# Start of the first expert: earlier first input load and W2 split, with the first-quarter work on ScalarE, VectorE and TensorE reordered

A Trainium2 kernel in raw Bass, reviewed for correctness before it was run.

## The reference

~~~python
import numpy as np
import jax
import jax.numpy as jnp
def _softmax(x, axis=-1):
    return jax.nn.softmax(x, axis=axis)
def _gelu(x):
    return jax.nn.gelu(x, approximate=True)
def _silu(x):
    return jax.nn.silu(x)
def _sigmoid(x):
    return jax.nn.sigmoid(x)
def _layernorm(x, axis=-1, eps=1e-05):
    m = jnp.mean(x, axis=axis, keepdims=True)
    v = jnp.var(x, axis=axis, keepdims=True)
    return (x - m) / jnp.sqrt(v + eps)
def _scatter_add(tgt, idx, src, axis=0):
    return tgt.at[idx].add(src)
def _segment_sum(src, seg, n):
    return jax.ops.segment_sum(src, seg, n)
kernel_name = 'mk_adaln_ffn_d1_seqx_r2_eb3615'
def setup_inputs(seed: int=0):
    np.random.seed(seed)
    _w = jnp.asarray
    def _rec_inputs():
        import jax
        import jax.numpy as jnp
        _rk = jax.random.key(seed)
        x = -0.0003929 + 0.9999 * jax.random.normal(jax.random.fold_in(_rk, 1), (4, 1024, 512), jnp.float32)
        _lenS = 1024 - jax.random.randint(jax.random.fold_in(_rk, 7), (4,), 0, max(1, 1024 // 4) + 1, jnp.int32)
        _lenS2 = 1024 - jax.random.randint(jax.random.fold_in(_rk, 8), (4,), 0, max(1, 1024 // 4) + 1, jnp.int32)
        itok_B_0_63 = jax.random.randint(jax.random.fold_in(_rk, 11), (4,), 0, 64, jnp.int32)
        return (x, itok_B_0_63)
    x, itok_B_0_63 = _rec_inputs()
    def _L0_cond_setup():
        import jax, jax.numpy as jnp
        import numpy as np
        NUM_CATEGORIES = 64
        INPUT_DIM = 512
        HIDDEN_DIM = 512
        B = 128
        S = 64
        key = jax.random.key(seed)
        kx, kc, kw = jax.random.split(key, 3)
        x = jax.random.normal(kx, (B, S, INPUT_DIM), dtype=jnp.float32)
        cat_ids = jax.random.randint(kc, (B,), 0, NUM_CATEGORIES, dtype=jnp.int32)
        W = 0.02 * jax.random.normal(kw, (NUM_CATEGORIES, INPUT_DIM, HIDDEN_DIM), dtype=jnp.float32)
        b = jnp.zeros((NUM_CATEGORIES, HIDDEN_DIM), dtype=jnp.float32)
        return {'x': x, 'cat_ids': cat_ids, 'W': W, 'b': b}
    _L0_cond_all = _L0_cond_setup()
    _L0_cond_in = {k: v for k, v in _L0_cond_all.items() if k in ('W', 'b')}
    del _L0_cond_all
    def _L0_ffn_setup():
        import math
        import jax, jax.numpy as jnp
        import numpy as np
        B, S, D, F, E = (8, 1024, 512, 2048, 8)
        CAPACITY_FACTOR = 1.0
        key = jax.random.key(seed)
        k1, k2, k3, k4 = jax.random.split(key, 4)
        x = jax.random.normal(k1, (B, S, D), dtype=jnp.float32)
        Wr = jax.random.normal(k2, (D, E), dtype=jnp.float32) * (1.0 / math.sqrt(D))
        W1 = jax.random.normal(k3, (E, D, F), dtype=jnp.float32) * (1.0 / math.sqrt(D))
        W2 = jax.random.normal(k4, (E, F, D), dtype=jnp.float32) * (1.0 / math.sqrt(F))
        return {'x': x, 'Wr': Wr, 'W1': W1, 'W2': W2}
    _L0_ffn_all = _L0_ffn_setup()
    _L0_ffn_in = {k: v for k, v in _L0_ffn_all.items() if k in ('Wr', 'W1', 'W2')}
    del _L0_ffn_all
    return {'x': x, 'itok_B_0_63': itok_B_0_63, 'L0_cond_W': _L0_cond_in['W'], 'L0_cond_b': _L0_cond_in['b'], 'L0_ffn_Wr': _L0_ffn_in['Wr'], 'L0_ffn_W1': _L0_ffn_in['W1'], 'L0_ffn_W2': _L0_ffn_in['W2']}
def reference(x, itok_B_0_63, L0_cond_W, L0_cond_b, L0_ffn_Wr, L0_ffn_W1, L0_ffn_W2):
    import jax
    import jax.numpy as jnp
    def _L0_cond_ref(x, cat_ids, W, b):
        import jax, jax.numpy as jnp
        import numpy as np
        NUM_CATEGORIES = 64
        INPUT_DIM = 512
        HIDDEN_DIM = 512
        B = 128
        S = 64
        selected_W = W[cat_ids]
        selected_b = b[cat_ids]
        out = jnp.einsum('bsd,bdh->bsh', x, selected_W) + selected_b[:, None, :]
        return out
    def _L0_ffn_ref(x, Wr, W1, W2):
        import math
        import jax, jax.numpy as jnp
        import numpy as np
        B, S, D, F, E = (8, 1024, 512, 2048, 8)
        CAPACITY_FACTOR = 1.0
        b, s, d = x.shape
        t = b * s
        cap = max(math.ceil(t * CAPACITY_FACTOR / E), 1)
        xf = x.reshape(t, d)
        probs = jax.nn.softmax(xf.astype(jnp.float32) @ Wr, axis=-1)
        eidx = jnp.argmax(probs, axis=-1)
        p_tok = jnp.take_along_axis(probs, eidx[:, None], axis=1)[:, 0]
        onehot = jax.nn.one_hot(eidx, E, dtype=jnp.int32)
        rank_all = jnp.cumsum(onehot, axis=0) - onehot
        rank = jnp.take_along_axis(rank_all, eidx[:, None], axis=1)[:, 0]
        keep = rank < cap
        slot = jnp.where(keep, rank, cap)
        dispatch = jnp.zeros((E, cap + 1), dtype=jnp.int32).at[eidx, slot].set(jnp.arange(t, dtype=jnp.int32))
        valid = jnp.zeros((E, cap + 1), dtype=bool).at[eidx, slot].set(keep)
        dispatch = dispatch[:, :cap]
        valid = valid[:, :cap]
        xe = xf[dispatch]
        h = jnp.maximum(jnp.einsum('ecd,edf->ecf', xe, W1), 0.0)
        ye = jnp.einsum('ecf,efd->ecd', h, W2)
        pe = p_tok[dispatch]
        ye = ye * (pe * valid.astype(ye.dtype))[:, :, None]
        y = jnp.zeros((t, d), dtype=x.dtype).at[dispatch.reshape(-1)].add(ye.reshape(E * cap, d).astype(x.dtype))
        return y.reshape(b, s, d)
    x = x + _L0_ffn_ref(_L0_cond_ref(x, itok_B_0_63, L0_cond_W, L0_cond_b), L0_ffn_Wr, L0_ffn_W1, L0_ffn_W2)
    return x
_drawn_inputs = setup_inputs
def setup_inputs(seed=0):
    import zlib
    import numpy as np
    out = dict(_drawn_inputs(seed))
    spreads = {'L0_cond_b': (0.0, 0.1)}
    factors = {}
    for name, (base, spread) in spreads.items():
        noise = np.random.default_rng([zlib.crc32(name.encode()), seed]).standard_normal(out[name].shape)
        drawn = base * np.exp(spread * noise) if base else spread * noise
        out[name] = jnp.asarray(drawn.astype(out[name].dtype))
    for name, factor in factors.items():
        out[name] = (out[name] * factor).astype(out[name].dtype)
    return out
~~~

## The kernel before

This version passed the check below.

Parts that the change does not touch are left out, as marked.

~~~python
import concourse.bass as bass
from concourse import mybir
from contextlib import ExitStack
def moe_kernel(nc, x, x_t, cat, cond_w, cond_wt, cond_b, cond_br, w_r, w_1, w_2, out, h_rows):
    f32, f32r = mybir.dt.float32, mybir.dt.float32r
    bf16, f16, u32 = mybir.dt.bfloat16, mybir.dt.float16, mybir.dt.uint32
    ALU = mybir.AluOpType
    ACTF = mybir.ActivationFunctionType
    AX = mybir.AxisListType
    P = 128
    TOKENS, D = x.shape
    E = w_r.shape[1]
    F = w_1.shape[2]
    CATS = cond_w.shape[0]
    BATCH = cat.shape[1]
    CAP = TOKENS // E
    DK = D // P
    CH = 512
    TPC = CH // P
    NCH = TOKENS // CH
    NT = TOKENS // P
    CPB = NCH // BATCH
    SB = CAP // P
    FT = F // P
    QF = CH // P
    QN = F // CH
    HB = 2 * QF
    HI, LO = 0, 1
    TPB = TPC * CPB
    G = 32
    M_TURN = [4, 8, 13, 18]
    M_SUM = [5, 10, 13, 18]
    ROUTE = [6, 11, 15, 20]
    CHOOSE = [8, 13, 18, 23]
    PLACE = [10, 15, 20, 25]
    FILL = [13, 18, 23, 27]
    SPLIT_X = [None, None, (3, 4), (6, 7), (12, 14), (16, 17), (21, 22), (22, 24)]
    SPLIT_W = [None, (4, 4, 5, 5), (11, 11, 12, 13), (16, 17, 18, 19)]
    KEEP_FIRST = 12
    LATE = 4
    EARLY = TOKENS - LATE * P
    BY_TILE = NT - 2 * TPC
    SPLIT_W1 = {NT - 9: 0, NT - 8: 3}
    FIRST_ORDER = (0, 3)
    NEXT_ORDER = (1, 0, 2, 3)
    TW = CH // 2
# ... lines 47 to 49 left out
    GROUPS = (2, 2, 2, 1)
    P1, P2, P3, P4 = (A11, B11), (A12, B21), (S4, B22), (A22, T4)
    P5, P6, P7 = (S1, T1), (S2, T2), (S3, T3)
    EVENTS = 10
    P5A, P5B, P6A, P2B, P7A, P3A, P7B, P3B, P4A, P4B = range(1, EVENTS + 1)
    FIRST_EVENTS = HB // 2
    Q = 4
    SKIP = 2 * TOKENS
    HALF = TOKENS // 2
    LOWER = 8192.0
    G = 32
    NG = CAP // G
    NQ = P // G
    ctx = ExitStack()
    with ctx:
        def sb(name, shape, dt):
            return ctx.enter_context(nc.sbuf_tensor(name, shape, dt))
        def sem(name):
            return ctx.enter_context(nc.semaphore(name))
        stage = sb("stage", [P, 4, DK, CH], f32)
        with nc.sbuf_tensor("x_more", [P, 2, DK, CH], f32) as x_more:
# ... lines 71 to 74 left out
        with nc.sbuf_tensor("early_rows", [P, SB, D], f32) as early_rows, \
                nc.sbuf_tensor("late_rest", [P, LATE, D], f32) as late_rest:
            pass
        w2s = sb("w2_split", [P, 2, 2, DK, CH], f32r)
        with nc.sbuf_tensor("xt_first", [P, 2, DK, CH], f32), \
                nc.sbuf_tensor("late_parts", [P, 3, LATE, D], bf16) as late_parts:
            pass
        with nc.sbuf_tensor("w1_sums", [P, 4, 2, TW], f32) as w1_sums, \
                nc.sbuf_tensor("x_split0", [P, 2, GROUPS[0], 2, TW], f32r) as x_split0, \
                nc.sbuf_tensor("x_split1", [P, 2, GROUPS[1], 2, TW], f32r) as x_split1, \
                nc.sbuf_tensor("x_split2", [P, 2, GROUPS[2], 2, TW], f32r) as x_split2, \
                nc.sbuf_tensor("h_first", [P, QF, 2, CH], f32), \
                nc.sbuf_tensor("first_x_sums", [P, 4, 2, TW], f32) as first_x_sums, \
                nc.sbuf_tensor("first_b12", [P, 2, 2, TW], f32r) as first_b12:
# ... lines 89 to 95 left out
        with nc.sbuf_tensor("turned", [P, DK, CH], f32) as turned:
# ... lines 97 to 147 left out
        y_ps = ctx.enter_context(nc.psum_tensor("y_ps", [P, SB, D], f32))
        acc_ps = ctx.enter_context(nc.psum_tensor("acc_ps", [P, 2, CH], f32))
        tp_ps = ctx.enter_context(nc.psum_tensor("tp_ps", [P, 2, CH], f32))
# ... lines 151 to 155 left out
        LEFT, RIGHT = slice(0, TW), slice(TW, CH)
# ... lines 157 to 242 left out
        A_LOADS = [BATCH, BATCH - 1, 1, 2]
# ... lines 244 to 249 left out
        def w1_sum(n):
            return w1_sums[:, n, :, :]
        def w1_raw(fh, kh, slot):
            return stage[:, slot, 2 * kh:2 * kh + 2, fh * TW:(fh + 1) * TW]
        def w1_group(grp, slot):
# ... lines 255 to 258 left out
            return w1_sums[:, 2 * (grp - 1):2 * grp, :, :].rearrange("p b k n -> p (b k) n")
        def x_raw(kh, th):
            return turned[:, 2 * kh:2 * kh + 2, th * TW:(th + 1) * TW]
        def x_group(grp):
# ... lines 263 to 266 left out
            return x_sums[:, 2 * (grp - 1):2 * grp, :, :].rearrange("p b k n -> p (b k) n")
        def split_part(tiles, grp, part):
            return tiles[grp][:, part, :, :, :].rearrange("p b k n -> p (b k) n")
        def first_a21(part):
            return w1s[A21[0]][:, part, A21[1], :, :]
        def first_x(block, part):
            return first_b12[:, part, :, :] if block == B12 else xes[block[0]][:, part, block[1], :, :]
        def steps(i, u, per):
            return i * (QN * per) + u * per
        def since(i, u, per):
            return steps(i, u - 1, per)
        def event(i, u, n):
            return steps(i, u, EVENTS) + (FIRST_EVENTS - EVENTS) + n
        x_v = x.rearrange("(e t p) d -> p e t d", p=P, t=BATCH)
        h_v = h_rows.rearrange("(c t p) d -> p c t d", p=P, t=TPC)
        block = ctx.enter_context(nc.Block(no_gpsimd_drain=True))
        @block.sync
        def _(sp):
            def load_w1(e, q, slot):
                sp.dma_start(stage[:, slot, :, :],
                             w1_v[:, bass.ds(e, 1), :, q * CH:(q + 1) * CH].rearrange("p o k f -> p (o k) f")
                             ).then_inc(s_stage[slot], 16)
            def load_w2(n, slot):
                sp.dma_start(stage[:, 2 + slot, :, :],
                             w2_v[:, bass.ds(n, 1), :, :].rearrange("p o k d -> p (o k) d")
                             ).then_inc(s_stage[2 + slot], 16)
            sp.dma_start(cat_sb[0:1, :], cat).then_inc(s_cat, 16)
            sp.wait_ge(s_cat, 16)
            def load_cat(b):
                return sp.value_load(cat_sb[0:1, b:b + 1])
            cats = [load_cat(0)]
            def cond_view(b):
                return cond_w[bass.ds(cats[b], 1), :, :].rearrange("o (k p) h -> p (o k) h", p=P)
            for k in range(DK):
                if k >= 1:
                    sp.dma_start(stage[:, 2, k, :], xt_v[:, k, 0:CH]).then_inc(s_x0[k], 16)
                sp.dma_start(stage[:, 1, k, :], cond_view(0)[:, k, :]).then_inc(s_w0[k], 16)
            def load_cond_wt(b):
                sp.dma_start(stage[:, 0, :, :], cond_wt[bass.ds(cats[b], 1), :, :].rearrange(
                    "o (p k) d -> p (o k) d", p=P)).then_inc(s_stage[0], 16)
            def load_xt(c):
                sp.dma_start(x_in[c % 4], xt_v[:, :, c * CH:(c + 1) * CH]).then_inc(s_xin[c % 4], 16)
            def load_bias_rows(b):
                sp.dma_start(b_rows[:, b, :], cond_br[bass.ds(cats[b], 1), :].to_broadcast([P, D])
                             ).then_inc(s_brow[b], 16)
            load_xt(1)
            load_bias_rows(0)
            load_cond_wt(0)
            cats += [load_cat(b) for b in range(1, BATCH)]
            sp.wait_ge(s_wr0, 1)
            sp.dma_start(wr32[:, :, 0:E], w_r.rearrange("(p k) e -> p k e", p=P)).then_inc(s_const, 16)
            for b in range(BATCH):
                sp.dma_start(b_col[:, b, :], cond_b[bass.ds(cats[b], 1), :].rearrange("o (p k) -> p (o k)", p=P)
                             ).then_inc(s_const, 16)
# ... lines 321 to 325 left out
            sp.wait_ge(s_wlo, DK)
            sp.dma_start(stage[:, 1, :, :], cond_view(1)).then_inc(s_stage[1], 16)
            load_xt(3)
            sp.wait_ge(s_turn, 1)
            load_cond_wt(1)
            load_bias_rows(1)
            def load_cond(b):
                sp.wait_ge(s_wlo, DK * b)
                sp.dma_start(stage[:, 1, :, :], cond_view(b)).then_inc(s_stage[1], 16)
                load_bias_rows(b)
            load_next_xt(4)
# ... lines 337 to 347 left out
            load_w2(0, 0)
            sp.wait_ge(s_turn, BATCH)
            load_w1(0, 0, 0)
            sp.wait_ge(s_wlo, DK * BATCH)
            load_w1(0, 1, 1)
            sp.wait_ge(s_xlo, DK + 2 * (NCH - 3))
            sp.wait_ge(s_lt, NCH - 2)
            load_w2(1, 1)
            for n in range(BY_TILE, NT):
                c, t = n // TPC, n % TPC
                sp.wait_ge(s_accf, n + 1)
                sp.dma_start(h_v[:, c, t, :], rows[:, c % 2, t, :]).then_inc(s_hmid if n < NT - LATE else s_hlast, 16)
            def load_x_rows(e):
                sp.dma_start(b_rows[:, :, :], x_v[:, bass.ds(e, 1), :, :].rearrange("p o t d -> p (o t) d")
                             ).then_inc(s_xrow, 16)
            def next_w1(i, u):
                sp.wait_ge(s_w1lo, steps(i, u + 2, len(GROUPS)))
                load_w1(i + (u + 3) // QN, (u + 3) % QN, (u + 3) % 2)
            def next_w2(i, u):
                sp.wait_ge(s_w2lo, steps(i, u + 1, 2))
                load_w2(i * QN + u + 2, u % 2)
            for s in range(SB):
                sp.wait_ge(s_hg[s], 16)
            sp.wait_ge(s_w1lo, len(GROUPS))
            load_w1(0, 2, 0)
            sp.wait_ge(s_accf, NT)
            load_x_rows(0)
            with sp.Fori(0, E - 1) as i:
                for u in range(QN):
                    next_w1(i, u)
                    next_w2(i, u)
                sp.wait_ge(s_drop, i * (16 * BATCH) + 16 * BATCH)
                load_x_rows(i + 1)
            next_w1(E - 1, 0)
# ... lines 382 to 384 left out
        def _(pool):
# ... lines 386 to 491 left out
            for e in range(E):
                for q in range(QN):
# ... lines 494 to 496 left out
                    if q == 0 and e >= 1:
                        if e + 1 < E:
                            pool.wait_ge(s_xelo, len(GROUPS) * e + 1)
                            gather_quarters(e + 1, 0)
                        for s in range(SB - 1):
# ... lines 502 to 516 left out
            pool.wait_ge(s_put, 16 * SB * E)
            pool.wait_ge(s_drop, 16 * BATCH * E)
        @block.scalar
        def _(act):
            def split_xt(c, h):
                act.wait_ge(s_xin[c % 4], 16 * (c // 4 + (c % 4 > 0)))
                if c >= 4:
                    act.wait_ge(s_acc, TPC * (c - 3))
                ks = slice(2 * h, 2 * h + 2)
                nc.scalar.activation(xts[:, c % 4, HI, ks, :], x_in[c % 4][:, ks, :], ACTF.Copy
                                     ).then_inc(s_xhi, 1)
            def split_first(k):
                act.wait_ge(s_x0[k], 16)
                nc.scalar.activation(xts[:, 0, HI, k, :], stage[:, 2, k, :], ACTF.Copy).then_inc(s_xhi, 1)
            def split_cond(b, k):
                if b == 0:
# ... lines 533 to 535 left out
                if b >= 2:
                    act.wait_ge(s_acc, TPC * CPB * (b - 1))
                cols = slice(0, CH // 2 if (b, k) == (0, 0) else CH)
                nc.scalar.activation(w2s[:, b % 2, HI, k, cols], stage[:, 1, k, cols], ACTF.Copy
# ... lines 540 to 545 left out
            def copy_logits(b):
                act.wait_ge(s_mcopy, b + 1)
                act.wait_ge(s_lt, CPB * (b + 1))
                nc.scalar.activation(logits_t[:, :, :].rearrange("p c n -> p (c n)"), logits_ps, ACTF.Identity,
                                     bias=bias_g[:, b:b + 1]).then_inc(s_ltc, 1)
            def copy_slots():
                act.wait_ge(s_tab, BATCH)
                nc.scalar.activation(slots[:, :], slots_ps, ACTF.Copy).then_inc(s_slots, 1)
            def exps(b):
                act.wait_ge(s_diff, b + 1)
                nc.scalar.activation(expo[:, :, :], diff[:, :, :], ACTF.Exp).then_inc(s_exp, 1)
            def split_w1(i, u, grp):
                slot = (u + 1) % 2
                act.wait_ge(s_stage[slot], steps(i, 0, 8) + 16 * (A_LOADS[slot] + (u + 1) // 2 + 1))
                if grp in (1, 2):
                    act.wait_ge(s_comb, since(i, u + 1, 4) + 2 * grp)
                nc.scalar.activation(split_part(w1s, grp, HI), w1_group(grp, slot), ACTF.Copy
                                     ).then_inc(s_w1hi, 1)
            def split_w2(i, u, half):
                slot = u % 2
                act.wait_ge(s_stage[2 + slot], steps(i, 0, 8) + 16 * (A_LOADS[2 + slot] + u // 2 + 1))
                ks = slice(2 * half, 2 * half + 2)
                nc.scalar.activation(w2s[:, slot, HI, ks, :], stage[:, 2 + slot, ks, :], ACTF.Copy
                                     ).then_inc(s_w2hi, 1)
            act.dma_start(stage[:, 2, 0, :], xt_v[:, 0, 0:CH]).then_inc(s_x0[0], 16)
            for k in range(DK):
                split_first(k)
# ... lines 573 to 579 left out
                    copy_logits(ROUTE.index(n))
                if n in CHOOSE:
                    exps(CHOOSE.index(n))
                for c in range(2, NCH):
                    for h in range(2):
                        if SPLIT_X[c][h] == n:
                            split_xt(c, h)
                for b in range(1, BATCH):
                    for k in range(DK):
                        if SPLIT_W[b][k] == n:
                            split_cond(b, k)
                if n == FILL[-1]:
                    copy_slots()
                if n in SPLIT_W1:
                    if SPLIT_W1[n] == 3:
                        act.wait_ge(s_lt, NCH)
                        act.wait_ge(s_xlo, DK + 2 * (NCH - 1))
                    split_w1(0, -1, SPLIT_W1[n])
            nc.scalar.activation(first_a21(HI), w1_raw(1, 0, 0), ACTF.Copy).then_inc(s_w1hi, 2)
            def late_first(i):
                act.wait_ge(s_accf, NT - LATE + i + 1)
                nc.scalar.activation(late_parts[:, 0, i, :], rows[:, 1, TPC - LATE + i, :], ACTF.Copy
                                     ).then_inc(s_part[0], 1)
            def late_second(i):
                act.wait_ge(s_rest, i + 1)
                nc.scalar.activation(late_parts[:, 1, i, :], late_rest[:, i, :], ACTF.Copy
                                     ).then_inc(s_part[1], 1)
            for i in range(LATE):
                late_first(i)
                late_second(i)
            def first_hi(block, source):
                nc.scalar.activation(first_x(block, HI), source, ACTF.Copy).then_inc(s_x0hi, 1)
            def copy_first(i, u, pair):
                act.wait_ge(s_accf, steps(i, u, QF) + NT - 1 + pair)
                nc.scalar.activation(upper(u)[pair][:, LEFT], lower(u)[pair][:, LEFT], ACTF.Copy).then_inc(s_copied, 1)
            def hold_fifth(i, u, pair):
                if u > 1:
                    act.wait_ge(s_add, since(i, u, 4) - 1 + pair)
                nc.scalar.activation(held[pair], lower(u)[pair][:, RIGHT], ACTF.Copy).then_inc(s_copied, 1)
            def relu(i, u, tile):
                nc.scalar.activation(hts[:, (u % 2) * QF + tile, HI, :], (upper(u) + lower(u))[tile], ACTF.Relu).then_inc(s_hhi, 1)
            def split_x(i, grp):
                act.wait_ge(s_tp, steps(i, 0, 1) + 2 * DK)
                if grp in (1, 2):
                    act.wait_ge(s_tcomb, steps(i, 0, 1) + 2 * grp)
                act.wait_ge(s_prod, event(i, QN - 1, (P2B, P2B, P4B, P3B)[grp]))
                nc.scalar.activation(split_part(xes, grp, HI), x_group(grp), ACTF.Copy).then_inc(s_xehi, 1)
            def relus_and_w1(i, u, more):
                new = more and u == QN - 1
                if more:
                    act.wait_ge(s_prod, event(i, u, P2B))
                    split_w1(i, u, 0)
                    split_w1(i, u, 1)
                act.wait_ge(s_prod, event(i, u, P3A))
                relu(i, u, 0)
                act.wait_ge(s_prod, event(i, u, P3B))
                relu(i, u, 1)
                if new:
                    split_x(i, 0)
                    split_x(i, 1)
                elif more and u > 1:
                    split_w1(i, u, 2)
                act.wait_ge(s_prod, event(i, u, P4A))
                relu(i, u, 2)
                act.wait_ge(s_prod, event(i, u, P4B))
                relu(i, u, 3)
                if new or u == 1:
                    split_w1(i, u, 2)
                if more:
                    split_w1(i, u, 3)
                if new:
                    split_x(i, 2)
                    split_x(i, 3)
            act.wait_ge(s_tp, 2)
            first_hi(B11, y_ps[:, 0:2, LEFT])
            nc.scalar.activation(x_raw(0, 1), y_ps[:, 0:2, RIGHT], ACTF.Copy).then_inc(s_x0c, 1)
            act.wait_ge(s_tp, DK)
            first_hi(B21, y_ps[:, 2:4, LEFT])
            nc.scalar.activation(x_raw(1, 1), y_ps[:, 2:4, RIGHT], ACTF.Copy).then_inc(s_x0r, 1)
            act.wait_ge(s_x0c, 1)
            first_hi(B12, x_raw(0, 1))
            act.wait_ge(s_x0r, 1)
            first_hi(B22, x_raw(1, 1))
            for n, (block, sums) in enumerate(((T1, 1), (T2, 3), (T3, 3), (T4, 4))):
                act.wait_ge(s_x0t, sums)
                first_hi(block, first_x_sums[:, n, :, :])
            split_w1(0, 0, 1)
            act.wait_ge(s_prod, 1)
            relu(0, 0, 0)
            act.wait_ge(s_prod, 2)
            split_w1(0, 0, 0)
            for tile in range(1, QF):
                act.wait_ge(s_prod, tile + 1)
                relu(0, 0, tile)
            split_w1(0, 0, 2)
            split_w1(0, 0, 3)
            def copies(i, u):
                act.wait_ge(s_prod, event(i, u, P5A))
                copy_first(i, u, 0)
                hold_fifth(i, u, 0)
                act.wait_ge(s_prod, event(i, u, P5B))
                copy_first(i, u, 1)
                hold_fifth(i, u, 1)
            def step(i, u, last=False):
                copies(i, u)
                for half in range(2):
                    split_w2(i, u, half)
                relus_and_w1(i, u, not last)
            copies(0, 1)
            for half in range(2):
                split_w2(0, 0, half)
            act.wait_ge(s_x0lo, 8)
            relus_and_w1(0, 1, True)
            for half in range(2):
                split_w2(0, 1, half)
            with act.Fori(0, E - 1) as i:
                for u in range(2, QN + 2):
                    step(i, u)
            for u in range(2, QN):
                step(E - 1, u, u == QN - 1)
        @block.vector
        def _(dve):
            chained = [0]
            def then(ins):
                chained[0] += 1
                ins.then_inc(s_dve, 1)
                dve.wait_ge(s_dve, chained[0])
            def split_xt(c, h):
                dve.wait_ge(s_xhi, DK + 2 * (c - 1) + h + 1)
# ... lines 709 to 726 left out
            def store_h(c, t):
                n = TPC * c + t
                if t == 0 and c >= 2:
                    dve.wait_ge(s_hst[c % 2], 16 * (c // 2))
                dve.wait_ge(s_acc, n + 1)
                if n % (TPC * CPB) == 0:
                    dve.wait_ge(s_brow[c // CPB], 16)
                nc.vector.tensor_tensor(rows[:, c % 2, t, :], cond_bank(n), b_rows[:, c // CPB, :],
                                        ALU.add).then_inc(s_accf, 1)
# ... lines 736 to 813 left out
            def split_w2(i, u, half):
                dve.wait_ge(s_w2hi, steps(i, u, 2) + half + 1)
                slot, ks = u % 2, slice(2 * half, 2 * half + 2)
                nc.vector.tensor_tensor(w2s[:, slot, LO, ks, :], stage[:, 2 + slot, ks, :],
                                        w2s[:, slot, HI, ks, :].bitcast(f32), ALU.subtract).then_inc(s_w2lo, 1)
            def make_tokens():
                by_e = "p s e -> p e s"
                dve.wait_ge(s_tab, BATCH + 1)
                then(nc.vector.tensor_copy(table[:, :, :, :], table_ps))
                code = table[:, :, :, 0].rearrange(by_e)
# ... lines 824 to 849 left out
            def first_half():
                dve.wait_ge(s_w0[0], 16)
                nc.vector.tensor_copy(w2s[:, 0, HI, 0, CH // 2:], stage[:, 1, 0, CH // 2:]).then_inc(s_whalf, 1)
                dve.wait_ge(s_whalf, 1)
            for k in range(DK):
# ... lines 855 to 889 left out
            split_a21()
            def first_lo(block, source, count):
                dve.wait_ge(s_x0hi, count)
                nc.vector.tensor_tensor(first_x(block, LO), source, first_x(block, HI).bitcast(f32), ALU.subtract
                                        ).then_inc(s_x0lo, 1)
            def first_sum(n, left, right):
                nc.vector.tensor_tensor(first_x_sums[:, n, :, :], left, right, ALU.subtract).then_inc(s_x0t, 1)
            def add_fifth(u, pair):
                nc.vector.tensor_tensor(upper(u)[pair][:, RIGHT], lower(u)[pair][:, LEFT], held[pair], ALU.add
                                        ).then_inc(s_add, 1)
            def end_fourth(u, pair):
                nc.vector.tensor_tensor(lower(u)[pair][:, RIGHT], lower(u)[pair][:, LEFT], held[pair], ALU.add
                                        ).then_inc(s_add, 1)
            def hidden_lo(i, u, tile):
                dve.wait_ge(s_hhi, steps(i, u, QF) + tile + 1)
                at = (u % 2) * QF + tile
                nc.vector.scalar_tensor_tensor(hts[:, at, LO, :], (upper(u) + lower(u))[tile], 0.0, hts[:, at, HI, :].bitcast(f32),
                                               ALU.max, ALU.subtract).then_inc(s_accf, 1)
            h_blocks = h_quart.rearrange("p (t j b) -> p b t j", b=DK, j=G)
            def transpose_chunk(k):
                nc.vector.transpose(turned[:, k, :].rearrange("p (t j) -> p t j", j=G), h_blocks[:, k, :, :]
                                    ).then_inc(s_tp, 1)
            def split_x(i, grp):
                dve.wait_ge(s_xehi, steps(i, 0, 1) + grp + 1)
                nc.vector.tensor_tensor(split_part(xes, grp, LO), x_group(grp), split_part(xes, grp, HI).bitcast(f32),
                                        ALU.subtract).then_inc(s_xelo, 1)
            def take_scale(i):
                dve.wait_ge(s_y, steps(i, 0, 1) + SB)
                nc.vector.tensor_copy(p_cur[:, :], p_all[:, bass.ds(i, 1), :].rearrange("p o s -> p (o s)")
                                      ).then_inc(s_pcur, 1)
                dve.wait_ge(s_pcur, i + 1)
                dve.wait_ge(s_xg, i * 64 + 64)
            def finish(i, s):
                dve.wait_ge(s_f2, steps(i, 0, 1) + s + 1)
                nc.vector.scalar_tensor_tensor(rows[:, 1, s, :], y_ps[:, s, :], p_cur[:, s:s + 1],
                                               rows[:, 1, s, :], ALU.mult, ALU.add).then_inc(s_y, 1)
            def add_fifths(i, u):
                dve.wait_ge(s_copied, since(i, u, 4) + 2)
                dve.wait_ge(s_prod, event(i, u, P6A))
                add_fifth(u, 0)
                dve.wait_ge(s_copied, since(i, u, 4) + 4)
                dve.wait_ge(s_prod, event(i, u, P2B))
                add_fifth(u, 1)
            def second_step():
                add_fifths(0, 1)
                dve.wait_ge(s_prod, event(0, 1, P7A))
                end_fourth(1, 0)
                split_w2(0, 0, 0)
                dve.wait_ge(s_prod, event(0, 1, P7B))
                end_fourth(1, 1)
                split_w2(0, 0, 1)
                split_w1(0, 1, 0)
                for tile in range(QF):
                    hidden_lo(0, 1, tile)
                for grp in range(1, len(GROUPS)):
                    split_w1(0, 1, grp)
                for half in range(2):
                    split_w2(0, 1, half)
            def step(i, u, last=False):
                new, done = u == QN - 1 and not last, u == QN
                for half in range(2):
                    split_w2(i, u, half)
                add_fifths(i, u)
                if done:
                    take_scale(i)
                    finish(i, 0)
                if not last:
                    split_w1(i, u, 0)
                    split_w1(i, u, 1)
                dve.wait_ge(s_prod, event(i, u, P7A))
                end_fourth(u, 0)
                hidden_lo(i, u, 0)
                dve.wait_ge(s_prod, event(i, u, P7B))
                end_fourth(u, 1)
                if done:
# ... lines 965 to 973 left out
                hidden_lo(i, u, 2)
                hidden_lo(i, u, 3)
                if new:
                    split_w1(i, u, 2)
                if not last:
                    split_w1(i, u, 3)
                if new:
                    split_x(i, 2)
                    split_x(i, 3)
                if done:
                    finish(i, 3)
            dve.wait_ge(s_x0c, 1)
            first_lo(B11, y_ps[:, 0:2, LEFT], 1)
            dve.wait_ge(s_x0r, 1)
            first_lo(B21, y_ps[:, 2:4, LEFT], 2)
            first_lo(B12, x_raw(0, 1), 3)
            first_lo(B22, x_raw(1, 1), 4)
            first_sum(0, x_raw(0, 1), y_ps[:, 0:2, LEFT])
            first_sum(2, y_ps[:, 2:4, RIGHT], x_raw(0, 1))
            dve.wait_ge(s_x0t, 1)
            first_sum(1, x_raw(1, 1), first_x_sums[:, 0, :, :])
            first_lo(T1, first_x_sums[:, 0, :, :], 5)
            dve.wait_ge(s_x0t, 3)
            first_sum(3, y_ps[:, 2:4, LEFT], first_x_sums[:, 1, :, :])
            for n, block in enumerate((T2, T3, T4)):
                first_lo(block, first_x_sums[:, n + 1, :, :], 6 + n)
            hidden_lo(0, 0, 0)
            split_w1(0, 0, 1)
            split_w1(0, 0, 0)
            for tile in range(1, QF):
                hidden_lo(0, 0, tile)
            for grp in range(2, len(GROUPS)):
                split_w1(0, 0, grp)
            dve.wait_ge(s_x0lo, 8)
            dve.wait_ge(s_x0t, 4)
            dve.sem_inc(s_y, SB)
            dve.sem_inc(s_xelo, 1)
            second_step()
            make_tables()
            dve.wait_ge(s_idx, 1)
            with dve.Fori(0, E - 1) as i:
                for u in range(2, QN + 2):
                    if u == QN - 1:
                        for k in (2, 3):
                            transpose_chunk(k)
                    step(i, u)
                    if u == QN - 2:
                        dve.wait_ge(s_hq, i * (16 * NG) + 16 * NG)
                        dve.wait_ge(s_xelo, steps(i, 0, 1) + 1)
                        for k in (0, 1):
                            transpose_chunk(k)
# ... lines 1025 to 1030 left out
        def _(pe):
            PARTS = ((HI, HI), (HI, LO), (LO, HI))
            def m_turn(b):
                pe.wait_ge(s_stage[0], 16 * (b + 1))
                if b == 0:
                    pe.wait_ge(s_const, 16 * (BATCH + 1))
                    pe.wait_ge(s_wr0, 2)
                    pe.wait_ge(s_accf, TPC)
                else:
                    pe.wait_ge(s_mcopy, b)
# ... lines 1041 to 1119 left out
            def cond_tile(c, t, between=None):
                n = TPC * c + t
                if t == 0:
                    pe.wait_ge(s_xlo, DK + 2 * c)
                    pe.wait_ge(s_wlo, DK * (c // CPB + 1))
                pe.wait_ge(s_accf, n - 3 if n < TPC + 3 else n - 2)
                for k in range(DK):
                    for a, w in PARTS:
# ... lines 1128 to 1131 left out
                    if k == 1 and between is not None:
                        between()
                last.then_inc(s_acc, 1)
            def spread_all():
                for q in range(NQ):
# ... lines 1137 to 1199 left out
            WITH_HIGH = ((HI, HI), (LO, HI))
            WITH_LOW = ((HI, LO),)
            def multiply(operands, out, pair, passes=WITH_HIGH + WITH_LOW, start=False):
                (wg, wb), (xg, xb) = operands
                f = slice(pair * P, (pair + 1) * P)
# ... lines 1205 to 1209 left out
                return last
            def times_block(tile, kh, th, passes):
                fh, pair = tile // 2, tile % 2
                wg, wb = ((A11, A12), (A21, A22))[fh][kh]
                block = ((B11, B12), (B21, B22))[kh][th]
                f = slice(pair * P, (pair + 1) * P)
                out = (upper(0) + lower(0))[tile][:, (LEFT, RIGHT)[th]]
                for k in range(2):
                    for w, a in passes:
                        last = nc.tensor.matmul(out, w1s[wg][:, w, wb, k, f], first_x(block, a)[:, k, :],
                                                start=(kh == 0 and th == 0 and k == 0 and (w, a) == (HI, HI)),
                                                stop=True, skip_group_check=True)
                return last
            def first_quarter():
                pe.wait_ge(s_accf, NT)
                pe.wait_ge(s_w1lo, 2)
                pe.wait_ge(s_quart, 1)
                for kh in range(2):
                    pe.wait_ge(s_x0hi, kh + 1)
                    for tile in range(QF):
                        if tile == 2:
                            pe.wait_ge(s_w1lo, len(GROUPS))
                        times_block(tile, kh, 0, WITH_HIGH)
                for kh in range(2):
                    pe.wait_ge(s_x0lo, kh + 1)
                    for tile in range(QF):
                        times_block(tile, kh, 0, WITH_LOW)
                pe.wait_ge(s_x0lo, 4)
                for tile in range(QF):
                    times_block(tile, 0, 1, WITH_HIGH + WITH_LOW)
                    times_block(tile, 1, 1, WITH_HIGH + WITH_LOW).then_inc(s_prod, 1)
            def wait_first_x(u, n):
                if u == 1:
                    pe.wait_ge(s_x0lo, n)
            def wait_x(i, u, grp):
                if u == QN:
                    pe.wait_ge(s_xelo, steps(i, 0, 1) + grp + 2)
            def first_and_fifth(i, u):
                pe.wait_ge(s_w1lo, steps(i, u, len(GROUPS)) + (2 if u == 1 else 1))
                wait_x(i, u, 0)
                pe.wait_ge(s_accf, steps(i, u, QF) + NT - 3)
                multiply(P1, lower(u)[0][:, LEFT], 0, start=True)
                pe.wait_ge(s_w1lo, steps(i, u, len(GROUPS)) + 2)
                wait_x(i, u, 1)
                wait_first_x(u, 5)
                multiply(P5, lower(u)[0][:, RIGHT], 0).then_inc(s_prod, 1)
                pe.wait_ge(s_accf, steps(i, u, QF) + NT - 2)
                multiply(P1, lower(u)[1][:, LEFT], 1, start=True)
                multiply(P5, lower(u)[1][:, RIGHT], 1).then_inc(s_prod, 1)
            def second_and_sixth(i, u):
                pe.wait_ge(s_copied, since(i, u, 4) + 2)
                wait_first_x(u, 6)
                multiply(P2, upper(u)[0][:, LEFT], 0)
                multiply(P6, lower(u)[0][:, LEFT], 0).then_inc(s_prod, 1)
                pe.wait_ge(s_copied, since(i, u, 4) + 4)
                multiply(P6, lower(u)[1][:, LEFT], 1)
                multiply(P2, upper(u)[1][:, LEFT], 1).then_inc(s_prod, 1)
            def seventh_and_third(i, u):
                pe.wait_ge(s_w1lo, steps(i, u, len(GROUPS)) + 3)
                wait_x(i, u, 2)
                wait_first_x(u, 7)
                pe.wait_ge(s_add, since(i, u, 4) + 1)
                multiply(P7, lower(u)[0][:, LEFT], 0).then_inc(s_prod, 1)
                wait_x(i, u, 3)
                multiply(P3, upper(u)[0][:, RIGHT], 0).then_inc(s_prod, 1)
                pe.wait_ge(s_add, since(i, u, 4) + 2)
                multiply(P7, lower(u)[1][:, LEFT], 1).then_inc(s_prod, 1)
                multiply(P3, upper(u)[1][:, RIGHT], 1).then_inc(s_prod, 1)
            def fourth(i, u):
                pe.wait_ge(s_w1lo, steps(i, u, len(GROUPS)) + 4)
                wait_first_x(u, 8)
                pe.wait_ge(s_add, since(i, u, 4) + 3)
                multiply(P4, lower(u)[0][:, LEFT], 0).then_inc(s_prod, 1)
                pe.wait_ge(s_add, since(i, u, 4) + 4)
                multiply(P4, lower(u)[1][:, LEFT], 1).then_inc(s_prod, 1)
            def second_product(i, q, s):
                first, last_q = q % QN == 0, q % QN == QN - 1
                if first:
                    pe.wait_ge(s_y, steps(i, q, 1) + s + 1)
                if s == 0:
                    pe.wait_ge(s_w2lo, steps(i, q + 1, 2))
                    pe.wait_ge(s_accf, steps(i, q + 1, QF) + NT)
                for jj in range(QF):
                    for a, w in PARTS:
# ... lines 1294 to 1322 left out
def kernel(**inputs):
# ... lines 1324 to 1345 left out
    args = [nc.dram_tensor(n, a.shape, mybir.dt.from_np(a.dtype), kind="ExternalInput").ap()
            for n, a in arrays.items()]
    out = nc.dram_tensor("out", x.shape, mybir.dt.float32, kind="ExternalOutput").ap()
    h_rows = nc.dram_tensor("h_rows", x.shape, mybir.dt.float32).ap()
# ... lines 1350 to 1353 left out
~~~

## The change

The change shortens the passage from the conditioning phase to the first expert's FFN. SP issues one x chunk load before it waits for the category ids, and ScalarE makes the high part of the first W2 quarter during tile 25 of the conditioning loop, once batch 2's weights are no longer needed. TensorE finishes the first hidden tiles in pairs. ScalarE and VectorE interleave the T-block splits, relus, hidden low parts and W1 splits, so that the second quarter's products can start sooner.

~~~diff
--- before.py
+++ after.py
@@ -289,18 +289,21 @@
             def load_w2(n, slot):
                 sp.dma_start(stage[:, 2 + slot, :, :],
                              w2_v[:, bass.ds(n, 1), :, :].rearrange("p o k d -> p (o k) d")
                              ).then_inc(s_stage[2 + slot], 16)
+            def load_first_x(k):
+                sp.dma_start(stage[:, 2, k, :], xt_v[:, k, 0:CH]).then_inc(s_x0[k], 16)
             sp.dma_start(cat_sb[0:1, :], cat).then_inc(s_cat, 16)
+            load_first_x(1)
             sp.wait_ge(s_cat, 16)
             def load_cat(b):
                 return sp.value_load(cat_sb[0:1, b:b + 1])
             cats = [load_cat(0)]
             def cond_view(b):
                 return cond_w[bass.ds(cats[b], 1), :, :].rearrange("o (k p) h -> p (o k) h", p=P)
             for k in range(DK):
-                if k >= 1:
-                    sp.dma_start(stage[:, 2, k, :], xt_v[:, k, 0:CH]).then_inc(s_x0[k], 16)
+                if k >= 2:
+                    load_first_x(k)
                 sp.dma_start(stage[:, 1, k, :], cond_view(0)[:, k, :]).then_inc(s_w0[k], 16)
             def load_cond_wt(b):
                 sp.dma_start(stage[:, 0, :, :], cond_wt[bass.ds(cats[b], 1), :, :].rearrange(
                     "o (p k) d -> p (o k) d", p=P)).then_inc(s_stage[0], 16)
@@ -594,8 +597,12 @@
                     if SPLIT_W1[n] == 3:
                         act.wait_ge(s_lt, NCH)
                         act.wait_ge(s_xlo, DK + 2 * (NCH - 1))
                     split_w1(0, -1, SPLIT_W1[n])
+                if n == NT - 7:
+                    act.wait_ge(s_acc, TPC * CPB * (BATCH - 1))
+                    for half in range(2):
+                        split_w2(0, 0, half)
             nc.scalar.activation(first_a21(HI), w1_raw(1, 0, 0), ACTF.Copy).then_inc(s_w1hi, 2)
             def late_first(i):
                 act.wait_ge(s_accf, NT - LATE + i + 1)
                 nc.scalar.activation(late_parts[:, 0, i, :], rows[:, 1, TPC - LATE + i, :], ACTF.Copy
@@ -659,36 +666,41 @@
             act.wait_ge(s_x0c, 1)
             first_hi(B12, x_raw(0, 1))
             act.wait_ge(s_x0r, 1)
             first_hi(B22, x_raw(1, 1))
-            for n, (block, sums) in enumerate(((T1, 1), (T2, 3), (T3, 3), (T4, 4))):
-                act.wait_ge(s_x0t, sums)
-                first_hi(block, first_x_sums[:, n, :, :])
             split_w1(0, 0, 1)
+            act.wait_ge(s_x0t, 1)
+            first_hi(T1, first_x_sums[:, 0, :, :])
             act.wait_ge(s_prod, 1)
             relu(0, 0, 0)
             act.wait_ge(s_prod, 2)
             split_w1(0, 0, 0)
-            for tile in range(1, QF):
-                act.wait_ge(s_prod, tile + 1)
-                relu(0, 0, tile)
+            relu(0, 0, 1)
+            act.wait_ge(s_x0t, 3)
+            first_hi(T2, first_x_sums[:, 1, :, :])
+            act.wait_ge(s_prod, 3)
+            relu(0, 0, 2)
+            first_hi(T3, first_x_sums[:, 2, :, :])
+            act.wait_ge(s_prod, 4)
+            relu(0, 0, 3)
             split_w1(0, 0, 2)
-            split_w1(0, 0, 3)
+            def copy_and_hold(i, u, pair):
+                act.wait_ge(s_prod, event(i, u, (P5A, P5B)[pair]))
+                copy_first(i, u, pair)
+                hold_fifth(i, u, pair)
             def copies(i, u):
-                act.wait_ge(s_prod, event(i, u, P5A))
-                copy_first(i, u, 0)
-                hold_fifth(i, u, 0)
-                act.wait_ge(s_prod, event(i, u, P5B))
-                copy_first(i, u, 1)
-                hold_fifth(i, u, 1)
+                for pair in range(2):
+                    copy_and_hold(i, u, pair)
             def step(i, u, last=False):
                 copies(i, u)
                 for half in range(2):
                     split_w2(i, u, half)
                 relus_and_w1(i, u, not last)
-            copies(0, 1)
-            for half in range(2):
-                split_w2(0, 0, half)
+            copy_and_hold(0, 1, 0)
+            act.wait_ge(s_x0t, 4)
+            first_hi(T4, first_x_sums[:, 3, :, :])
+            copy_and_hold(0, 1, 1)
+            split_w1(0, 0, 3)
             act.wait_ge(s_x0lo, 8)
             relus_and_w1(0, 1, True)
             for half in range(2):
                 split_w2(0, 1, half)
@@ -922,23 +934,24 @@
             def finish(i, s):
                 dve.wait_ge(s_f2, steps(i, 0, 1) + s + 1)
                 nc.vector.scalar_tensor_tensor(rows[:, 1, s, :], y_ps[:, s, :], p_cur[:, s:s + 1],
                                                rows[:, 1, s, :], ALU.mult, ALU.add).then_inc(s_y, 1)
+            def add_fifth_of(i, u, pair):
+                dve.wait_ge(s_copied, since(i, u, 4) + 2 + 2 * pair)
+                dve.wait_ge(s_prod, event(i, u, (P6A, P2B)[pair]))
+                add_fifth(u, pair)
             def add_fifths(i, u):
-                dve.wait_ge(s_copied, since(i, u, 4) + 2)
-                dve.wait_ge(s_prod, event(i, u, P6A))
-                add_fifth(u, 0)
-                dve.wait_ge(s_copied, since(i, u, 4) + 4)
-                dve.wait_ge(s_prod, event(i, u, P2B))
-                add_fifth(u, 1)
+                for pair in range(2):
+                    add_fifth_of(i, u, pair)
             def second_step():
-                add_fifths(0, 1)
+                add_fifth_of(0, 1, 0)
+                split_w2(0, 0, 0)
+                add_fifth_of(0, 1, 1)
+                split_w2(0, 0, 1)
                 dve.wait_ge(s_prod, event(0, 1, P7A))
                 end_fourth(1, 0)
-                split_w2(0, 0, 0)
                 dve.wait_ge(s_prod, event(0, 1, P7B))
                 end_fourth(1, 1)
-                split_w2(0, 0, 1)
                 split_w1(0, 1, 0)
                 for tile in range(QF):
                     hidden_lo(0, 1, tile)
                 for grp in range(1, len(GROUPS)):
@@ -988,23 +1001,25 @@
             first_lo(B21, y_ps[:, 2:4, LEFT], 2)
             first_lo(B12, x_raw(0, 1), 3)
             first_lo(B22, x_raw(1, 1), 4)
             first_sum(0, x_raw(0, 1), y_ps[:, 0:2, LEFT])
+            split_w1(0, 0, 1)
             first_sum(2, y_ps[:, 2:4, RIGHT], x_raw(0, 1))
+            first_lo(T1, first_x_sums[:, 0, :, :], 5)
             dve.wait_ge(s_x0t, 1)
             first_sum(1, x_raw(1, 1), first_x_sums[:, 0, :, :])
-            first_lo(T1, first_x_sums[:, 0, :, :], 5)
+            hidden_lo(0, 0, 0)
             dve.wait_ge(s_x0t, 3)
             first_sum(3, y_ps[:, 2:4, LEFT], first_x_sums[:, 1, :, :])
-            for n, block in enumerate((T2, T3, T4)):
-                first_lo(block, first_x_sums[:, n + 1, :, :], 6 + n)
-            hidden_lo(0, 0, 0)
-            split_w1(0, 0, 1)
             split_w1(0, 0, 0)
-            for tile in range(1, QF):
-                hidden_lo(0, 0, tile)
-            for grp in range(2, len(GROUPS)):
-                split_w1(0, 0, grp)
+            hidden_lo(0, 0, 1)
+            first_lo(T2, first_x_sums[:, 1, :, :], 6)
+            hidden_lo(0, 0, 2)
+            first_lo(T3, first_x_sums[:, 2, :, :], 7)
+            hidden_lo(0, 0, 3)
+            split_w1(0, 0, 2)
+            first_lo(T4, first_x_sums[:, 3, :, :], 8)
+            split_w1(0, 0, 3)
             dve.wait_ge(s_x0lo, 8)
             dve.wait_ge(s_x0t, 4)
             dve.sem_inc(s_y, SB)
             dve.sem_inc(s_xelo, 1)
@@ -1229,16 +1244,17 @@
                     for tile in range(QF):
                         if tile == 2:
                             pe.wait_ge(s_w1lo, len(GROUPS))
                         times_block(tile, kh, 0, WITH_HIGH)
-                for kh in range(2):
-                    pe.wait_ge(s_x0lo, kh + 1)
-                    for tile in range(QF):
-                        times_block(tile, kh, 0, WITH_LOW)
-                pe.wait_ge(s_x0lo, 4)
-                for tile in range(QF):
-                    times_block(tile, 0, 1, WITH_HIGH + WITH_LOW)
-                    times_block(tile, 1, 1, WITH_HIGH + WITH_LOW).then_inc(s_prod, 1)
+                for tiles in ((0, 1), (2, 3)):
+                    for kh in range(2):
+                        pe.wait_ge(s_x0lo, kh + 1)
+                        for tile in tiles:
+                            times_block(tile, kh, 0, WITH_LOW)
+                    pe.wait_ge(s_x0lo, 4)
+                    for tile in tiles:
+                        times_block(tile, 0, 1, WITH_HIGH + WITH_LOW)
+                        times_block(tile, 1, 1, WITH_HIGH + WITH_LOW).then_inc(s_prod, 1)
             def wait_first_x(u, n):
                 if u == 1:
                     pe.wait_ge(s_x0lo, n)
             def wait_x(i, u, grp):
~~~

## The check

The check is the build for the chip, then a run in the instruction-level simulator with its race detector on. The run must end, and the outputs must be finite and agree with the reference within bounds. The ways it can end:

A. it passes
B. a data race: two accesses to the same memory (SBUF, PSUM or DRAM) that nothing orders, a PSUM bank conflict among them
C. a semaphore race: a wait that different increments can meet, or an increment or clear that is not ordered with a wait and can change what the wait sees
D. deadlock or hang: instructions wait on each other for ever, whether the build finds the cycle, the simulator stops, or the run times out
E. NaN or inf turns up in an output or on the way
F. wrong values: finite, but they differ from the reference by more than the check allows
G. a read of memory that was never written or still holds another tile's data, or an access out of bounds
H. the build refuses the kernel: no space, an operand or instruction that the hardware rules do not allow, or a check of the builder such as low-precision accumulation
I. the chip stops the program with an error

## The review, before the run

**Least trusted: the early `split_w2(0, 0, half)` at `n == NT - 7`**

- It writes `w2s[:, 0, HI, ks, :]` at n = 25. `act.wait_ge(s_acc, TPC * CPB * (BATCH - 1))` is s_acc ≥ 24, so PE has finished batch 2's tiles, the last readers of slot 0 as a conditioning weight. That hazard is closed.
- `w2s` is not the only tensor at these addresses. Just before it stands `with nc.sbuf_tensor("early_rows", [P, SB, D], f32) ..., late_rest ...: pass`, so both are released before `w2s = sb("w2_split", ...)` takes the same space.
- Sizes per partition: `early_rows` is 4·512·4 = 8 KiB and `late_rest` is 8 KiB. One `w2s` part is 4·512·4 = 8 KiB. `early_rows` therefore lies on slot 0 HI and `late_rest` on slot 0 LO.
- The lifetimes agree. Slot 0 is free after tile 23, while slot 1 serves batch 3 until tile 31. `late_second` reads `late_rest` only after `late_first(i)` has waited for `s_accf` ≥ 29 + i.
- The early rows are filled near the end of the conditioning loop. The slot list is copied at `FILL[-1]` = 27, and SP waits for `s_hg[s]` only after the last tile stores.
- The old code split W2 after `copies(0, 1)`, behind s_prod ≥ 6. By then PE had consumed the first expert's rows, so the alias was dead.
- The new write comes before that lifetime, and nothing writes HI again. Neither `s_acc` ≥ 24 nor the stage wait concerns the writers of `early_rows`.
- If slots of late tokens are cleared before the gather (that code is not shown), the clear and the ScalarE write can both start from s_acc ≥ 24 with no edge between them. That is an unordered write pair.
- If only the gather writes there, it may be ordered through `copy_slots`. HI then holds rows of h, and `LO = stage - HI` partly compensates. On a chip the sum loses f32r precision and the `h_lo · w_hi` term is wrong, so the result is finite but inaccurate.

**Checked and found safe**

- W2 load: `split_w2(0,0)` needs s_stage[2] ≥ 32. SP issues `load_w2(0, 0)` before `load_w1(0, 0, 0)`, which ScalarE already awaits at n = 23. No deadlock.
- `load_first_x(1)` uses its own `s_x0[1]` and does not depend on the category. Each k is still loaded once.
- s_x0hi and s_x0lo: the order stays B11, B21, B12, B22, T1 to T4, so counts 5 to 8 keep their meaning for `wait_first_x`.
- s_x0t: sums arrive as 0, 2, 1, 3. T1 waits for 1, T2 for 3, T3 follows that wait, and T4 waits for 4.
- s_w1hi and s_w1lo: both engines still go 1, 0, 2, 3.
- Deadlock: VectorE's T4 low part needs ScalarE past `copy_and_hold(0, 1, 0)`, that is s_prod ≥ 5 and s_accf ≥ 35. P5A needs s_w1lo ≥ 6, s_accf ≥ 33 and s_x0lo ≥ 5. VectorE has issued all of these earlier. Pair 1 needs s_prod ≥ 6 and s_accf ≥ 36, and `hidden_lo(0, 0, 3)` precedes T4. No cycle.
- `second_step`: the moved W2 low splits need only s_w2hi, which is already set. PE cannot wait on them before P7A.
- `first_quarter`: s_prod 1 to 4 still mean tiles 0 to 3. `split_w1(0,0,0)` after s_prod 2 overwrites the group of tiles 0 and 1 only.
- PSUM: the single `start` per tile bank still comes first. The Trainium skill page "PSUM — Partial Sum Buffer" says it clears the bits of the whole bank, so RIGHT overwrites and then accumulates. Relus read banks whose products are finished.
- `first_x_sums` and `first_b12`: `act.wait_ge(s_x0lo, 8)` still precedes `relu(0, 1, ...)`. `relu(0, 0, ...)` appears to land in the `h_first` half.
- `y_ps`: `sem_inc(s_y, SB)` still follows the last sum.

**Chances**

A 8%, B 54%, C 1%, D 3%, E 2%, F 27%, G 3%, H 1%, I 1%

Forecast: B

## The result

The version failed with a data race.

~~~text
RaceCondition: Single-core race (core 0)
WRITE(w2_split) without proper synchronization with prior op WRITE(early_rows) which is Pool instruction #29, but this WRITE is only synchronized with Pool instructions through #22.
Prior Instruction I-326 :  PL Memset wait:S[acc_full]>=24 out=[dt.float32@early_rows_set:[[2048, 128], [1, 2048]]] mode=Const constant=0  update:S[early_rows_zeroed]++1
Current Instruction I-1449 : ACT Activation wait:S[stage2_full]>=32 out=[dt.float32r@w2_split_set:[[8192, 128], [1, 1024]]] in=[dt.float32@stage_set+4096:[[8192, 128], [1, 1024]], 0, 1, 0] func=ActivationFunctionType.Copy  update:S[w2_hi_done]++1
~~~

## The repair

A later version passed the same check. Against the failing version:

~~~diff
--- before.py
+++ after.py
@@ -592,22 +592,18 @@
                         if SPLIT_W[b][k] == n:
                             split_cond(b, k)
                 if n == FILL[-1]:
                     copy_slots()
                 if n in SPLIT_W1:
                     if SPLIT_W1[n] == 3:
                         act.wait_ge(s_lt, NCH)
                         act.wait_ge(s_xlo, DK + 2 * (NCH - 1))
                     split_w1(0, -1, SPLIT_W1[n])
-                if n == NT - 7:
-                    act.wait_ge(s_acc, TPC * CPB * (BATCH - 1))
-                    for half in range(2):
-                        split_w2(0, 0, half)
             nc.scalar.activation(first_a21(HI), w1_raw(1, 0, 0), ACTF.Copy).then_inc(s_w1hi, 2)
             def late_first(i):
                 act.wait_ge(s_accf, NT - LATE + i + 1)
                 nc.scalar.activation(late_parts[:, 0, i, :], rows[:, 1, TPC - LATE + i, :], ACTF.Copy
                                      ).then_inc(s_part[0], 1)
             def late_second(i):
                 act.wait_ge(s_rest, i + 1)
                 nc.scalar.activation(late_parts[:, 1, i, :], late_rest[:, i, :], ACTF.Copy
                                      ).then_inc(s_part[1], 1)
@@ -662,20 +658,22 @@
             nc.scalar.activation(x_raw(0, 1), y_ps[:, 0:2, RIGHT], ACTF.Copy).then_inc(s_x0c, 1)
             act.wait_ge(s_tp, DK)
             first_hi(B21, y_ps[:, 2:4, LEFT])
             nc.scalar.activation(x_raw(1, 1), y_ps[:, 2:4, RIGHT], ACTF.Copy).then_inc(s_x0r, 1)
             act.wait_ge(s_x0c, 1)
             first_hi(B12, x_raw(0, 1))
             act.wait_ge(s_x0r, 1)
             first_hi(B22, x_raw(1, 1))
             split_w1(0, 0, 1)
+            split_w2(0, 0, 0)
             act.wait_ge(s_x0t, 1)
             first_hi(T1, first_x_sums[:, 0, :, :])
+            split_w2(0, 0, 1)
             act.wait_ge(s_prod, 1)
             relu(0, 0, 0)
             act.wait_ge(s_prod, 2)
             split_w1(0, 0, 0)
             relu(0, 0, 1)
             act.wait_ge(s_x0t, 3)
             first_hi(T2, first_x_sums[:, 1, :, :])
             act.wait_ge(s_prod, 3)
             relu(0, 0, 2)
~~~

## Which parts matter

Each of these was run through the same check:

- only the part of the repair at lines 601 to 604 (from `if n == NT - 7:`) of the failing version: deadlocked ("DeadlockException: Deadlock detected! / simulate(): machine quiescent with 33 timeline(s) still parked — deadlock: /   core 0 I-1519: parked on SemWait { wait: SyncWait { sync_type: semaphore, id: 145, ant_name: Some("block_products_done"), wait_mode: sem_ge_imm, wait_value: Some(12), wait_reg: None }, receive_overhead_ns: 8 }")
- only the part of the repair at lines 671 to 673 (from `act.wait_ge(s_x0t, 1)`) of the failing version: failed with a data race, as before

## Why

**Fault.** The change added this block to the conditioning loop on ScalarE:

- `if n == NT - 7:`
- `act.wait_ge(s_acc, TPC * CPB * (BATCH - 1))`
- `split_w2(0, 0, half)`

With NT = 32, TPC = 4, CPB = 2 and BATCH = 4, this is n = 25 and a wait for `s_acc` ≥ 24. That wait proves PE has finished with slot 0 of `w2s` as conditioning weights. It proves nothing about the other tenant of those bytes.

`early_rows` is opened and released with `pass` just before `w2s = sb("w2_split", ...)`, so the two may share addresses. The tool pairs them.

**How the message arises.**

- The prior op is a Pool memset of 2048 fp32 per partition, which is all of `early_rows` (SB · D = 4 · 512). It waits for `S[acc_full]>=24`.
- The current op is a ScalarE copy into `w2_split` at offset 0. It writes 1024 float32r elements per partition, the `half` = 0 part of slot 0 HI. Its wait `S[stage2_full]>=32` is `16 * (A_LOADS[2] + 0 + 1)` = 16 · 2, the arrival of the first W2 quarter.
- `acc_full` fits `s_acc`, which `last.then_inc(s_acc, 1)` raises on PE, though the naming line is left out. On that reading both writes start from the same PE count and neither waits for the other.
- The tool says ScalarE is ordered with Pool only through #22, and the memset is #29.

The conflict goes beyond two writes. By its signal `early_rows_zeroed`, the memset seems to open the life of `early_rows`, which, going by its name and size, has yet to hold the first expert's rows. The early split puts W2 there before that life is over.

**Repair.** It deletes the block at n = 25. It places `split_w2(0, 0, 0)` after `split_w1(0, 0, 1)` and `split_w2(0, 0, 1)` after `first_hi(T1, ...)`. At that point ScalarE has passed `act.wait_ge(s_tp, DK)` and read the first expert's values from `y_ps`. The lines that carry the order from the memset through the gather to `s_tp` are left out, but the repaired version passes with the race detector on. On that reading this cures the fault because W2 now enters the bytes after the rows have left them.

**Part runs.**

- Only the added lines, with the early block kept: data race as before. The added lines alone do not remove the race and the full repair does, so the deletion is needed.
- Only the deletion: deadlock on `block_products_done` ≥ 12. No line then makes the high part of W2 quarter 0.

In code order for the second run:

- VectorE's `second_step` has `add_fifth_of(0, 1, 0)`, then `split_w2(0, 0, 0)`, then `add_fifth_of(0, 1, 1)`.
- ScalarE has `relus_and_w1(0, 1, True)`, then `split_w2(0, 1, half)`, now its first increments of `s_w2hi`.
- PE's `seventh_and_third` raises `s_prod` to 9 and then 10, then waits for `s_add` ≥ 2.

VectorE waits for `s_w2hi` ≥ 1, which only ScalarE's later split would give. ScalarE waits for `event(0, 1, P3B)` = 10 − 6 + 8 = 12 before `relu(0, 1, 1)`. PE cannot reach 12, because `s_add` = 2 comes from the `add_fifth_of(0, 1, 1)` behind VectorE's wait. The message does not name the engine of I-1519; the value 12 fits ScalarE.

Both parts are needed: one removes the race and the other restores the producer.

**Not involved.** The earlier `load_first_x(1)`, the paired tiles in `first_quarter` and the other reorderings of splits and relus stay in the passing version.

**Not settled.** The runs do not show what the outputs would have been, or whether `late_rest` clashed as well.

## On a chip

Very likely yes: the skill's "Trainium Architecture — The Big Picture" says engines run independently and that unsynchronised access to the same memory is a real hazard. One order lets the memset, and any row writes after it, destroy the high part of W2, and the other puts W2 values into the buffer apparently meant for the first expert's rows, so finite wrong results are the likely harm. The gather and its readers are in lines left out, and no chip run is shown.

## The review in hindsight

The review was right in letter and place. The deciding step was to ask who else owns the bytes of `w2s`, beyond its earlier use as conditioning weights. It read the `pass` blocks as released space, sized `early_rows` at 8 KiB against one 8 KiB part of `w2s`, and concluded that "Neither `s_acc` ≥ 24 nor the stage wait concerns the writers of `early_rows`."

It then described the unseen op in advance, as a possibility (a clear before the gather): "the clear and the ScalarE write can both start from s_acc ≥ 24 with no edge between them". The tool's memset has a wait of 24 on `acc_full`, as described.

The review also placed `late_rest` on slot 0 LO. No message tests that, and the verdict did not need it.

Its line that the moved W2 low splits "need only s_w2hi, which is already set" holds for this version. The deletion-only run shows how much rests on it: without the early producer, that wait on VectorE closes a cycle.

## What to carry to other kernels

When a write is moved earlier, list every tensor that shares its bytes, including those opened and released just to reserve an alias. Check the new position against the first write and the last access of each of them. A wait that frees the buffer from one earlier user need not say anything about another, and two writers released by the same count are not ordered with each other by that count. When the moved write also feeds another engine, move it and do not just delete it: here deletion alone turned the race into a deadlock.
